# Rank phase: edge payload interleaved in pairs, column masks moved to PSUM as 32-bit words and split in two halves

A Trainium2 kernel in raw Bass, reviewed for correctness before it was run.

## The reference

~~~python
import numpy as np
import jax
import jax.numpy as jnp
def _softmax(x, axis=-1):
    return jax.nn.softmax(x, axis=axis)
def _gelu(x):
    return jax.nn.gelu(x, approximate=True)
def _silu(x):
    return jax.nn.silu(x)
def _sigmoid(x):
    return jax.nn.sigmoid(x)
def _layernorm(x, axis=-1, eps=1e-05):
    m = jnp.mean(x, axis=axis, keepdims=True)
    v = jnp.var(x, axis=axis, keepdims=True)
    return (x - m) / jnp.sqrt(v + eps)
def _scatter_add(tgt, idx, src, axis=0):
    return tgt.at[idx].add(src)
def _segment_sum(src, seg, n):
    return jax.ops.segment_sum(src, seg, n)
kernel_name = 'mk_gps_d1_gnn_r16_dc8996'
def setup_inputs(seed: int=0):
    np.random.seed(seed)
    _w = jnp.asarray
    def _rec_inputs():
        import jax
        import jax.numpy as jnp
        _gk = jax.random.key(seed)
        x = -0.0002117 + 1 * jax.random.normal(jax.random.fold_in(_gk, 1), (6250, 256), jnp.float32)
        src = jax.random.randint(jax.random.fold_in(_gk, 2), (100000,), 0, 6250, jnp.int32)
        dst = jax.random.randint(jax.random.fold_in(_gk, 3), (100000,), 0, 6250, jnp.int32)
        _o = jnp.argsort(dst, stable=True)
        src = src[_o]
        dst = dst[_o]
        edge_weight = jax.random.uniform(jax.random.fold_in(_gk, 12), (100000,), jnp.float32, 0.0, 1)
        return (x, src, dst, edge_weight)
    x, src, dst, edge_weight = _rec_inputs()
    def _L0_gnn_setup():
        import jax, jax.numpy as jnp
        import numpy as np
        N_NODES = 6250
        N_EDGES = 200000
        D_IN = 256
        D_OUT = 256
        key = jax.random.key(seed)
        k1, k2, k3, k4, k5, k6 = jax.random.split(key, 6)
        x = jax.random.normal(k1, (N_NODES, D_IN), dtype=jnp.float32)
        edge_row = jax.random.randint(k2, (N_EDGES,), 0, N_NODES, dtype=jnp.int32)
        edge_col = jax.random.randint(k3, (N_EDGES,), 0, N_NODES, dtype=jnp.int32)
        edge_val = jax.random.uniform(k4, (N_EDGES,), dtype=jnp.float32)
        bound = 1.0 / np.sqrt(D_IN)
        W = jax.random.uniform(k5, (D_OUT, D_IN), minval=-bound, maxval=bound, dtype=jnp.float32)
        b = jax.random.uniform(k6, (D_OUT,), minval=-bound, maxval=bound, dtype=jnp.float32)
        return {'x': x, 'edge_row': edge_row, 'edge_col': edge_col, 'edge_val': edge_val, 'W': W, 'b': b}
    _L0_gnn_all = _L0_gnn_setup()
    _L0_gnn_in = {k: v for k, v in _L0_gnn_all.items() if k in ('W', 'b')}
    del _L0_gnn_all
    def _L0_mix_setup():
        import jax, jax.numpy as jnp
        import numpy as np
        NUM_HEADS = 8
        key = jax.random.key(seed)
        ks = jax.random.split(key, 5)
        B, N, C = (8, 1024, 256)
        x = jax.random.normal(ks[0], (B, N, C), dtype=jnp.float32)
        Wq = jax.random.normal(ks[1], (C, C), dtype=jnp.float32) * 0.02
        Wkv = jax.random.normal(ks[2], (2 * C, C), dtype=jnp.float32) * 0.02
        Wproj = jax.random.normal(ks[3], (C, C), dtype=jnp.float32) * 0.02
        bproj = jnp.zeros((C,), dtype=jnp.float32)
        return {'x': x, 'Wq': Wq, 'Wkv': Wkv, 'Wproj': Wproj, 'bproj': bproj}
    _L0_mix_all = _L0_mix_setup()
    _L0_mix_in = {k: v for k, v in _L0_mix_all.items() if k in ('Wq', 'Wkv', 'Wproj', 'bproj')}
    del _L0_mix_all
    def _L0_ffn_setup():
        import jax, jax.numpy as jnp
        import numpy as np
        B, S, D, H, E, K = (8, 512, 256, 1024, 8, 2)
        key = jax.random.key(seed)
        ks = jax.random.split(key, 7)
        s_in = 1.0 / np.sqrt(D)
        s_hid = 1.0 / np.sqrt(H)
        return {'x': jax.random.normal(ks[0], (B, S, D), dtype=jnp.float32), 'Wg': jax.random.uniform(ks[1], (E, D), jnp.float32, -s_in, s_in), 'bg': jax.random.uniform(ks[2], (E,), jnp.float32, -s_in, s_in), 'W1': jax.random.uniform(ks[3], (E, H, D), jnp.float32, -s_in, s_in), 'b1': jax.random.uniform(ks[4], (E, H), jnp.float32, -s_in, s_in), 'W2': jax.random.uniform(ks[5], (E, D, H), jnp.float32, -s_hid, s_hid), 'b2': jax.random.uniform(ks[6], (E, D), jnp.float32, -s_hid, s_hid)}
    _L0_ffn_all = _L0_ffn_setup()
    _L0_ffn_in = {k: v for k, v in _L0_ffn_all.items() if k in ('Wg', 'bg', 'W1', 'b1', 'W2', 'b2')}
    del _L0_ffn_all
    return {'x': x, 'src': src, 'dst': dst, 'edge_weight': edge_weight, 'L0_gnn_W': _L0_gnn_in['W'], 'L0_gnn_b': _L0_gnn_in['b'], 'L0_mix_Wq': _L0_mix_in['Wq'], 'L0_mix_Wkv': _L0_mix_in['Wkv'], 'L0_mix_Wproj': _L0_mix_in['Wproj'], 'L0_mix_bproj': _L0_mix_in['bproj'], 'L0_ffn_Wg': _L0_ffn_in['Wg'], 'L0_ffn_bg': _L0_ffn_in['bg'], 'L0_ffn_W1': _L0_ffn_in['W1'], 'L0_ffn_b1': _L0_ffn_in['b1'], 'L0_ffn_W2': _L0_ffn_in['W2'], 'L0_ffn_b2': _L0_ffn_in['b2']}
def reference(x, src, dst, edge_weight, L0_gnn_W, L0_gnn_b, L0_mix_Wq, L0_mix_Wkv, L0_mix_Wproj, L0_mix_bproj, L0_ffn_Wg, L0_ffn_bg, L0_ffn_W1, L0_ffn_b1, L0_ffn_W2, L0_ffn_b2):
    import jax
    import jax.numpy as jnp
    def _L0_gnn_ref(x, edge_row, edge_col, edge_val, W, b):
        import jax, jax.numpy as jnp
        import numpy as np
        N_NODES = 6250
        N_EDGES = 200000
        D_IN = 256
        D_OUT = 256
        gathered = edge_val[:, None] * x[edge_col]
        agg = jax.ops.segment_sum(gathered, edge_row, num_segments=N_NODES)
        return jnp.einsum('nd,od->no', agg, W) + b
    def _L0_mix_ref(x, Wq, Wkv, Wproj, bproj):
        import jax, jax.numpy as jnp
        import numpy as np
        NUM_HEADS = 8
        B, N, C = x.shape
        h = NUM_HEADS
        d = C // h
        q = jnp.einsum('bnc,oc->bno', x, Wq).reshape(B, N, h, d).transpose(0, 2, 1, 3)
        kv = jnp.einsum('bnc,oc->bno', x, Wkv).reshape(B, N, 2, h, d)
        k = kv[:, :, 0].transpose(0, 2, 1, 3)
        v = kv[:, :, 1].transpose(0, 2, 1, 3)
        q = jax.nn.elu(q) + 1.0
        k = jax.nn.elu(k) + 1.0
        k_sum = k.sum(axis=2)
        D_inv = 1.0 / jnp.maximum(jnp.einsum('bhnd,bhd->bhn', q, k_sum), 1e-06)
        context = jnp.einsum('bhnd,bhne->bhde', k, v)
        attn = jnp.einsum('bhnd,bhde->bhne', q, context) * D_inv[..., None]
        out = attn.transpose(0, 2, 1, 3).reshape(B, N, C)
        out = jnp.einsum('bnc,oc->bno', out, Wproj) + bproj
        return out
    def _L0_ffn_ref(x, Wg, bg, W1, b1, W2, b2):
        import jax, jax.numpy as jnp
        import numpy as np
        B, S, D, H, E, K = (8, 512, 256, 1024, 8, 2)
        gate_scores = jnp.einsum('bsd,ed->bse', x, Wg) + bg
        topk_scores, topk_idx = jax.lax.top_k(gate_scores, K)
        topk_probs = jax.nn.softmax(topk_scores, axis=-1)
        combine = jnp.sum(topk_probs[..., None] * jax.nn.one_hot(topk_idx, E, dtype=x.dtype), axis=-2)
        out = jnp.zeros_like(x)
        for e in range(E):
            h = jax.nn.relu(jnp.einsum('bsd,hd->bsh', x, W1[e]) + b1[e])
            y = jnp.einsum('bsh,dh->bsd', h, W2[e]) + b2[e]
            out = out + combine[..., e:e + 1] * y
        return out
    xn = _layernorm(x, axis=-1)
    x = x + _L0_gnn_ref(xn, src, dst, edge_weight, L0_gnn_W, L0_gnn_b) + _L0_mix_ref(xn[None], L0_mix_Wq, L0_mix_Wkv, L0_mix_Wproj, L0_mix_bproj)[0]
    x = x + _L0_ffn_ref(_layernorm(x, axis=-1)[None], L0_ffn_Wg, L0_ffn_bg, L0_ffn_W1, L0_ffn_b1, L0_ffn_W2, L0_ffn_b2)[0]
    return x
_drawn_inputs = setup_inputs
def setup_inputs(seed=0):
    import zlib
    import numpy as np
    out = dict(_drawn_inputs(seed))
    spreads = {'L0_mix_bproj': (0.0, 0.1)}
    factors = {'L0_mix_Wq': 8.0,
     'L0_mix_Wkv': 8.0,
     'L0_mix_Wproj': 8.0,
     'L0_ffn_bg': 2.765,
     'L0_ffn_b1': 8.0,
     'L0_ffn_b2': 7.214}
    for name, (base, spread) in spreads.items():
        noise = np.random.default_rng([zlib.crc32(name.encode()), seed]).standard_normal(out[name].shape)
        drawn = base * np.exp(spread * noise) if base else spread * noise
        out[name] = jnp.asarray(drawn.astype(out[name].dtype))
    for name, factor in factors.items():
        out[name] = (out[name] * factor).astype(out[name].dtype)
    return out
~~~

## The kernel before

This version passed the check below.

Parts that the change does not touch are left out, as marked.

~~~python
import numpy as np
import concourse.bass as bass
from concourse import mybir
from contextlib import ExitStack
F32, F16, I32, U32, U16 = (mybir.dt.float32, mybir.dt.float16, mybir.dt.int32, mybir.dt.uint32, mybir.dt.uint16)
ALU = mybir.AluOpType
ACT = mybir.ActivationFunctionType
AX = mybir.AxisListType
P = 128
N, D = 6250, 256
NT = -(-N // P)
TAIL = N - (NT - 1) * P
NP = NT * P
BR = 2 * P
NB = -(-N // BR)
E = 100000
EF = E // P
ER = E - EF * P
GT, NG = 28, 28
EC = GT * NG
RUN, SC, PC = 8, 32, 4
KG, RPT = SC // RUN, P // RUN
RUNS = (E + NG * NB * (RUN - 1)) // RUN
ETM = (RUNS + NB * (RPT - 1)) // RPT
UG, RB, HG, OG, BG, LEAD = 12, 8, 6, 5, 3, 5
GAIN = 6
ET = -(-ETM // (2 * UG)) * 2 * UG
assert EC > EF and GT * P + NB * (RUN - 1) <= SC * P and 4 * BR <= 2048
NE, H, TOP = 8, 1024, 2
MT = (TOP * N + NE * (P - 1)) // P
HB = H // P
DH = D // P
HEAD = 32
EPS = 1e-5
DEN_MIN = 1e-6
MISC = 3776
REC = 2440
CH = DH * NE * H // 1024
ROW = 2 * D + 2 * NE
# ... lines 40 to 72 left out
def build(nc, A, out):
    ctx = ExitStack()
    with ctx:
        c = Core()
        c.sem = nc.alloc_semaphore
        sb = lambda name, n, dt=F32: ctx.enter_context(nc.sbuf_tensor(name, [P, n], dt))
# ... lines 79 to 94 left out
        ps = ctx.enter_context(nc.psum_tensor("ps", [P, 8 * 512], F32))
        c.bank = [ps[:, 512 * i:512 * i + 512] for i in range(8)]
        c.wide = [ps[:, 1024 * i:1024 * i + 1024] for i in range(4)]
        wide16 = c.big[:, :].bitcast(F16)
# ... lines 99 to 102 left out
        dram = lambda name, shape, dt=F32: nc.dram_tensor(name, shape, dt).ap()
        c.rec_d = dram("rec_d", (ET * RPT + NG * KG * P, RUN * PC), F16)
        c.blk_d = dram("blk_d", (1, ET), I32)
        c.z_d = dram("z_d", (NP, 2 * D), F16)
# ... lines 107 to 116 left out
def rank(nc, c, A):
    big, misc, rec = Arena(c.big, 32768), Arena(c.misc, MISC), Arena(c.rec, REC)
    rec.t = c.rec[:, :].bitcast(F32)
    hots = big.take(NB * EC, F16)
    onehot = matrix(hots, NB, EC)
    pick1 = matrix(big.take(NB * P, F16), NB, P)
    band = big.take(5 * P, F16)
    before_f, differ = big.take(P), big.take(P)
    mask, upto, base = (big.take(EC) for _ in range(3))
    place = c.pos[:, 0:EC].bitcast(F32)
    hi16, blk16 = (big.take(EC, F16) for _ in range(2))
    lo16 = blk16
    blk_i, low_i, high_i = (big.take(EC, I32) for _ in range(3))
    int1, int2, int3 = (a.bitcast(I32) for a in (mask, upto, base))
    KR = SC * P // RUN
    kio = big.take(KR, F16)
    ind_v, ind_g = ([big.take(KR, F16) for _ in range(2)] for _ in range(2))
    number = big.take(64)
    dummies, first_run, fresh_runs, runs_before, delta, ones = (big.take(NG) for _ in range(6))
    runs_i = big.take(2 * NG, I32)
    inreal, tiles_f, end = (big.take(2) for _ in range(3))
    tiles_i = big.take(2, I32)
    dd16 = matrix(big.take(2 * NG, F16), NG, 2)
    few = big.take(2, F16)
    zeros = big.take(P * PC // 2)
    ones_row = big.take(P)
    most2, clamp, s_f, both = (big.take(4) for _ in range(4))
    bits = big.take(2, I32)
    eps = big.take(2)
    src, dst, wgt = (big.take(EC, I32) for _ in range(3))
    pieces = big.take(PC * EC * 2, F16).rearrange("p (k n a) -> p k n a", k=PC, a=2)
    pairs = pieces.bitcast(I32)[:, :, :, 0]
    slot_no = matrix(big.take(P * GT, F16), P, GT)
    col_no = big.take(SC, F16)
    junk = [matrix(big.take(D), 1, D) for _ in range(4)]
    ring = Arena(c.big, 32768)
    slot_hot = [matrix(ring.take(P * GT, F16), P, GT) for _ in range(2)]
    col_hot = [matrix(ring.take(SC * GT, F16), GT, SC) for _ in range(2)]
    prod = [ring.take(PC * SC * GT, F16).rearrange("p (n k c) -> p n k c", k=PC, c=SC) for _ in range(2)]
    masks = [ring.take(SC * GT, U16) for _ in range(2)]
    assert ring.at <= NB * EC // 2
    prod32 = [p.bitcast(I32) for p in prod]
    tile_no = rec.take(ET)
    started = rec.take(ET, F16)
    blk_row = rec.take(ET, I32)
    kconst, shifted = misc.take(NG * KG), misc.take(NG * KG)
    slot16, col16 = (misc.take(EC, F16) for _ in range(2))
    to = misc.take(NG * KG, I32)
    what = [misc.take(SC * PC, F16) for _ in range(4)]
    less, var, std, rstd, nbias = (misc.take(NT) for _ in range(5))
    wz = matrix(misc.take(DH * D), DH, D)
    xn = [misc.take(D) for _ in range(2)]
    zo = [misc.take(2 * D, F16) for _ in range(2)]
    xT = [matrix(misc.take(D), DH, P) for _ in range(2)]
    counts, row = c.wide[0], c.wide[1]
    prefix = [c.wide[u] for u in (1, 2, 0)]
    firsts, begins, diffs = c.bank[4][:, 0:NG], c.bank[4][:, 64:65], c.bank[4][:, 128:128 + NG]
    sort_ps = [c.bank[u][:, 0:PC * SC] for u in range(2)]
    tr_ps = [c.bank[4 + u][:, 0:D] for u in range(2)]
    z_ps = [c.bank[6 + u][:, 0:D] for u in range(2)]
    dest_at = matrix(c.bank[6][:, 0:2 * NG * KG], NG * KG, 2)
    Z = NT // (NG // 4)
    share = lambda i: range(i // 4 * Z + i % 4 * 2, i // 4 * Z + min(i % 4 * 2 + 2, Z))
    XC = 7
    HALF, EARLY = NT // 2, 26
    def passed(e, sem, m):
        if m >= 2:
            e.wait_ge(sem, m - 1)
    def stored(e, sems, m):
        if m >= 2:
            e.wait_ge(sems[m % 2], 16 * (m // 2))
    S = lambda name: c.sem("rank_" + name)
    s_src, s_load, s_wz, s_blank, s_out, s_spread = map(S, ("src", "load", "wz", "blank", "out", "spread"))
    s_x = [S(f"x{k}") for k in range(XC)]
    s_sum, s_sq, s_pick, s_started = map(S, ("sum", "square", "pick", "started"))
    s_preset, s_x0, s_zero, s_g, s_c, s_k, s_cast = map(S, ("preset", "xzero", "zero", "gpsimd", "vector", "consts", "cast"))
    s_hot, s_cnt, s_runs, s_sta, s_end, s_row, s_blkrow, s_delta, s_diff, s_base = map(S, (
        "hot", "counts", "runs", "starts", "end", "row", "blkrow", "delta", "diff", "base"))
    s_pre, s_pos, s_ind, s_indg, s_dest, s_to, s_low, s_int, s_piece = map(S, (
        "prefix", "pos", "ind", "ind_gpsimd", "dest", "to", "low", "ints", "pieces"))
    s_std, s_norm, s_xn, s_tr, s_xt, s_z, s_zh, s_zo = map(S, ("std", "norm", "xn", "tr", "xt", "z", "zhigh", "zo"))
    s_max, s_mt, s_mr, s_mb, s_scale, s_whi, s_wlo = map(S, ("max", "most_t", "most_r", "most_b", "scale", "whigh", "wlow"))
    s_zs, s_xs = [S("zstore0"), S("zstore1")], [S("xstore0"), S("xstore1")]
    s_col, s_mask, s_hots, s_prod, s_sorted, s_what = map(S, ("colhot", "colmask", "slothot", "prod", "sorted", "what"))
    s_sc = [S(f"scatter{u}") for u in range(4)]
    cols = [(0, 512), (512, EC)]
    one = lambda a: a.rearrange("p (a t) -> p a t", a=1)
    twice = lambda a: a.rearrange("p (n a) -> p n a", a=1).to_broadcast([P, EC, 2])
    grouped = lambda a: matrix(a, NG, GT)
    last = NT - 1
    ON_GPSIMD = [g for g in range(NG) if g % 7 in (1, 3, 5)]
    ON_VECTOR = [g for g in range(NG) if g not in ON_GPSIMD]
    reach_at = [2 + g * 22 // NG for g in range(NG)]
    with nc.Block(no_gpsimd_drain=True) as block:
        @block.sync
        def _(e):
            def edges_in(t, a, sem):
                e.dma_start(t[:, 0:EF], a[0:EF * P].rearrange("(p t) -> p t", p=P)).then_inc(sem, 16)
                if sem is s_src:
                    e.wait_ge(s_preset, 3)
                e.dma_start(t[0:ER, EF:EF + 1], a[EF * P:E].rearrange("(p t) -> p t", t=1)).then_inc(sem, 16)
            edges_in(src, A["src"], s_src)
            edges_in(wgt, A["edge_weight"].bitcast(I32), s_load)
            edges_in(dst, A["dst"], s_load)
            e.dma_start(wz, A["gnn_wT"]).then_inc(s_wz, 16)
# ... lines 222 to 250 left out
        def _(e):
            g = Chain(e, s_g)
            iota = lambda t, pattern, base=0, by=0: g.add(e.iota(
                t, pattern=pattern, base=base, channel_multiplier=by, allow_small_or_imprecise_dtypes=True))
            select = lambda out, t, op, base, pattern, by, fill=0.0: e.affine_select(
# ... lines 256 to 297 left out
            def scatter(i):
                e.wait_ge(s_what, i + 1)
                for n in range(KG):
                    k = i * KG + n
# ... lines 302 to 309 left out
        def _(e):
            v = Chain(e, s_c)
            e.memset(src[:, EF:EC], NP + P).then_inc(s_preset, 1)
            e.memset(dst[:, EF:EC], 0).then_inc(s_preset, 1)
            e.memset(wgt[:, EF:EC], 0).then_inc(s_preset, 1)
            e.memset(c.acc[:, last * D:], 0.0).then_inc(s_x0, 1)
            e.memset(zeros, 0.0).then_inc(s_zero, 1)
# ... lines 317 to 329 left out
            e.wait_ge(s_load, 64)
            e.tensor_reduce(most2[:, 0:1], wgt.bitcast(F32), AX.X, ALU.max, apply_absolute_value=True).then_inc(s_max, 1)
            e.wait_ge(s_cnt, 1)
            v.link(e.tensor_tensor_scan(upto, mask, counts[:, 0:EC], 0.0, ALU.mult, ALU.add))
# ... lines 334 to 346 left out
            v.add(e.tensor_tensor(end[:, 0:1], begins, tiles_f[:, 0:1], ALU.add))
            v.link(e.tensor_scalar(end[:, 1:2], begins, float(RPT), None, ALU.mult))
            e.nop().then_inc(s_end, 1)
            v.link(e.scalar_tensor_tensor(out=delta, in0=runs_before, scalar=end[:, 1:2], in1=first_run,
                                          op0=ALU.add, op1=ALU.subtract))
            e.wait_ge(s_k, 8)
            e.scalar_tensor_tensor(out=delta, in0=delta, scalar=inreal[:, 0:1], in1=dummies,
                                   op0=ALU.mult, op1=ALU.add).then_inc(s_delta, 1)
            e.tensor_copy(c.before, before_f).then_inc(s_cast, 1)
            v.link(e.scalar_tensor_tensor(out=grouped(base), in0=first_run.rearrange("p (g a) -> p g a", a=1).to_broadcast([P, NG, GT]),
                                          scalar=float(RUN), in1=grouped(base), op0=ALU.mult, op1=ALU.add))
            v.link(e.tensor_copy(hi16, base))
            v.add(e.tensor_tensor(lo16, base, hi16, ALU.subtract))
            e.wait_ge(s_diff, 1)
            v.link(e.tensor_copy(dd16[:, :, 0], diffs))
            v.add(e.tensor_tensor(dd16[:, :, 1], diffs, dd16[:, :, 0], ALU.subtract))
            v.sync()
            e.nop().then_inc(s_base, 1)
            def gains(n):
# ... lines 366 to 369 left out
                elif n == 1:
                    e.wait_ge(s_mt, 1)
                    v.link(e.tensor_reduce(clamp[0:2, 0:1], c.bank[7][0:2, 0:P], AX.X, ALU.max))
                    v.link(e.tensor_scalar(clamp[0:2, 0:1], clamp[0:2, 0:1], 2.0 ** -60, 2.0 ** 60, ALU.max, ALU.min))
                    v.link(e.tensor_scalar(bits[0:2, 0:1], clamp[0:2, 0:1].bitcast(I32), 0x7F800000, None, ALU.bitwise_and))
                    v.add(e.tensor_scalar(s_f[0:2, 0:1].bitcast(I32), bits[0:2, 0:1], -1.0, (254.0 + GAIN) * 2 ** 23, ALU.mult, ALU.add))
                    v.link(e.tensor_scalar(s_f[0:2, 1:2].bitcast(I32), bits[0:2, 0:1], GAIN * 2 ** 23, None, ALU.subtract))
                    v.add(e.tensor_scalar(both[0:2, 0:2], c.ident[0:2, 0:2], s_f[0:2, 0:1], None, ALU.mult))
                    e.tensor_scalar(both[0:2, 2:4], c.ident[0:2, 0:2], s_f[0:2, 1:2], None, ALU.mult).then_inc(s_mr, 1)
                else:
                    e.wait_ge(s_mb, 1)
                    v.add(e.tensor_copy(c.gscale, c.bank[7][:, 256:258]))
                    v.link(e.tensor_copy(both, c.bank[7][:, 256:260]))
                    e.tensor_tensor(c.gain, both[:, 2:3], both[:, 3:4], ALU.mult).then_inc(s_scale, 1)
            def moments(n):
                part = slice(0, HALF) if n == 0 else slice(HALF, NT)
                e.wait_ge(s_std, n + 1)
                v.link(e.reciprocal(rstd[:, part], std[:, part]))
                e.scalar_tensor_tensor(out=nbias[:, part], in0=less[:, part], scalar=16.0, in1=rstd[:, part],
                                       op0=ALU.mult, op1=ALU.mult).then_inc(s_norm, 1)
            def whole(n):
                if n == 0:
                    e.tensor_scalar(int3, dst, 3, None, ALU.bitwise_and).then_inc(s_low, 1)
                elif n == 1:
                    e.wait_ge(s_low, 1)
                    e.scalar_tensor_tensor(out=pieces[:, 1, :, :], in0=twice(int3), scalar=float(BR), in1=twice(low_i),
                                           op0=ALU.mult, op1=ALU.add).then_inc(s_int, 1)
                elif n == 2:
                    e.tensor_scalar(high_i, dst, 2, None, ALU.logical_shift_right).then_inc(s_int, 1)
                else:
                    e.wait_ge(s_whi, 1)
                    e.scalar_tensor_tensor(out=pieces[:, 3, :, :], in0=twice(wgt.bitcast(F32)), scalar=c.gscale[:, 0:1],
                                           in1=pieces[:, 2, :, :], op0=ALU.mult, op1=ALU.subtract).then_inc(s_wlo, 1)
            def indicate(n):
                k = ON_VECTOR.index(n)
                if k >= 2:
                    e.wait_ge(s_dest, ON_VECTOR[k - 2] + 1)
                e.tensor_scalar(ind_v[k % 2], kio, first_run[:, n:n + 1], None, ALU.is_ge).then_inc(s_ind, 1)
            e.wait_ge(s_g, 15)
            for b in range(NB):
                e.wait_ge(s_pre, b + 1)
                e.copy_predicated(place, onehot[:, b, :].bitcast(U16), prefix[b % 3][:, 0:EC]).then_inc(s_pos, 1)
                if b in (0, 2, 4):
                    gains(b // 2)
                if b in (5, 6, 7, 12):
                    whole((5, 6, 7, 12).index(b))
                if b == 18:
                    moments(0)
# ... lines 418 to 422 left out
            v.add(e.tensor_scalar(blk_i, int1, 10, None, ALU.logical_shift_right))
            v.add(e.tensor_scalar(int2, int1, RUN - 1, None, ALU.bitwise_and))
            e.wait_ge(s_int, 1)
            v.link(e.tensor_scalar(int3, int1, 3, P - 1, ALU.logical_shift_right, ALU.bitwise_and))
            v.add(e.scalar_tensor_tensor(out=col16, in0=blk_i, scalar=float(RUN), in1=int2, op0=ALU.mult, op1=ALU.add))
            v.link(e.tensor_copy(slot16, int3))
            e.wait_ge(s_piece, 1)
            e.wait_ge(s_wlo, 1)
            def column(i):
                across = lambda a: a.rearrange("p (n a) -> p n a", a=1)
                e.tensor_tensor(col_hot[i % 2], one(col_no).to_broadcast([P, GT, SC]),
                                across(col16[:, i * GT:(i + 1) * GT]).to_broadcast([P, GT, SC]), ALU.is_equal).then_inc(s_col, 1)
            def hot(i):
                u = i % 2
                if i >= 2:
                    e.wait_ge(s_sorted, i - 1)
                edges = slice(i * GT, (i + 1) * GT)
                e.tensor_tensor(slot_hot[u], slot_no, one(slot16[:, edges]).to_broadcast([P, P, GT]), ALU.is_equal).then_inc(s_hots, 1)
                if i == 0:
                    e.wait_ge(s_dest, NG)
                    v.link(e.tensor_tensor(shifted, dest_at[:, :, 0], kconst, ALU.add))
                    e.tensor_tensor(to, dest_at[:, :, 1], shifted, ALU.add).then_inc(s_to, 1)
                if i == 8:
                    moments(1)
                e.wait_ge(s_mask, i + 1)
                e.tensor_tensor(prod32[u], masks[u].bitcast(I32).rearrange("p (n k c) -> p n k c", n=GT, k=1).to_broadcast([P, GT, PC, SC // 2]),
                                pairs[:, :, edges].rearrange("p k (n c) -> p n k c", c=1).to_broadcast([P, GT, PC, SC // 2]),
                                ALU.bitwise_and).then_inc(s_prod, 1)
                if i < NG - 1:
                    column(i + 1)
                for m in share(i):
                    e.wait_ge(s_zh, m + 1)
                    e.scalar_tensor_tensor(out=zo[m % 2][:, D:2 * D], in0=z_ps[m % 2], scalar=c.gscale[:, 1:2],
                                           in1=zo[m % 2][:, 0:D], op0=ALU.mult, op1=ALU.subtract).then_inc(s_zo, 1)
            column(0)
            for i in range(NG):
                hot(i)
        @block.scalar
        def _(e):
            e.wait_ge(s_k, 2)
            e.copy(pick1, c.ident[:, 0:NB].rearrange("p (t a) -> p t a", a=1).to_broadcast([P, NB, P])).then_inc(s_pick, 1)
            root = 1.0 / 16.0
            def total(t):
                if t >= 2:
                    e.wait_ge(s_sum, t - 1)
                e.activation(junk[t % 2], c.acc3[:, t:t + 1, :], ACT.Copy, scale=-root / D, accum_out=less[:, t:t + 1]).then_inc(s_sum, 1)
            def square(t):
                e.wait_ge(s_sum, t + 1)
                if t >= 2:
                    e.wait_ge(s_sq, t - 1)
                e.activation(junk[2 + t % 2], c.acc3[:, t:t + 1, :], ACT.Square, bias=less[:, t:t + 1], scale=root,
                             accum_out=var[:, t:t + 1]).then_inc(s_sq, 1)
            def deviation(n):
                part = slice(0, HALF) if n == 0 else slice(HALF, NT)
                e.wait_ge(s_sq, NT if n else HALF)
                e.activation(std[:, part], var[:, part], ACT.Sqrt, bias=eps[:, 0:1]).then_inc(s_std, 1)
            e.wait_ge(s_c, 1)
            for k in range(XC // 2 + 1):
                e.wait_ge(s_x[k], 16)
                n = range(k * XC, min(k * XC + XC, HALF))
                for t in n:
                    total(t)
                for t in n:
                    square(t)
            deviation(0)
            e.wait_ge(s_scale, 1)
            e.activation(pieces[:, 2, :, :], twice(wgt.bitcast(F32)), ACT.Copy, scale=c.gscale[:, 0:1]).then_inc(s_whi, 1)
            e.wait_ge(s_int, 2)
            e.copy(pieces[:, 0, :, :], twice(high_i)).then_inc(s_piece, 1)
            def norm(m):
                if m in (0, HALF):
                    e.wait_ge(s_norm, 2 if m else 1)
                passed(e, s_tr, m)
                e.activation(xn[m % 2], c.acc3[:, m:m + 1, :], ACT.Identity, bias=nbias[:, m:m + 1],
                             scale=rstd[:, m:m + 1]).then_inc(s_xn, 1)
            def turned(m):
                e.wait_ge(s_tr, m + 1)
                passed(e, s_z, m)
                stored(e, s_xs, m)
                e.copy(xT[m % 2], matrix(tr_ps[m % 2], DH, P)).then_inc(s_xt, 1)
            def high(m):
                e.wait_ge(s_z, m + 1)
                stored(e, s_zs, m)
                e.activation(zo[m % 2][:, 0:D], z_ps[m % 2], ACT.Copy, scale=c.gscale[:, 1:2]).then_inc(s_zh, 1)
            rest = [(f, t) for k in range(XC // 2, XC) for f in (total, square) for t in range(max(HALF, k * XC), k * XC + XC)]
            e.wait_ge(s_x[XC - 1], 32)
            for k in range(XC // 2 + 1, XC - 1):
                e.wait_ge(s_x[k], 16)
            for f, t in rest[:EARLY]:
                f(t)
            for m in share(0):
                norm(m)
            def mask(i):
                e.wait_ge(s_col, i + 1)
                if i >= 2:
                    e.wait_ge(s_prod, i - 1)
                e.activation(matrix(masks[i % 2], GT, SC), col_hot[i % 2], ACT.Copy, scale=65535.0).then_inc(s_mask, 1)
            e.wait_ge(s_row, 1)
            e.activation(blk_row[0:1, :], row[0:1, 0:ET], ACT.Copy, scale=float(BR * D // P)).then_inc(s_blkrow, 1)
            mask(0)
            def evict(i):
                e.wait_ge(s_sorted, i + 1)
                if i >= 4:
                    e.wait_ge(s_sc[i % 4], 16 * KG * (i // 4))
                e.copy(what[i % 4].rearrange("p (c k) -> p c k", k=PC),
                       matrix(sort_ps[i % 2], PC, SC).rearrange("p k c -> p c k")).then_inc(s_what, 1)
            def sorting(i):
                for m in share(i):
                    turned(m)
                for m in share(i):
                    high(m)
                if i < NG - 1:
                    for m in share(i + 1):
                        norm(m)
                    mask(i + 1)
                for f, t in rest[EARLY + i * 6:EARLY + i * 6 + 6]:
                    f(t)
                evict(i)
                if EARLY + i * 6 < len(rest) <= EARLY + i * 6 + 6:
                    deviation(1)
            for i in range(NG):
                sorting(i)
        @block.tensor
        def _(e):
# ... lines 547 to 599 left out
            for b in range(NB):
                places(b)
                if b == 1:
                    e.wait_ge(s_max, 2)
                    e.transpose(c.bank[7][0:2, 0:P], most2[:, 0:2], c.ident).then_inc(s_mt, 1)
                if b == 3:
                    e.wait_ge(s_mr, 1)
                    e.matmul(c.bank[7][:, 256:260], ones_row[0:2, :], both[0:2, :], start=True, stop=True).then_inc(s_mb, 1)
                for g in range(NG):
                    if reach_at[g] == b:
                        reach(g)
            e.wait_ge(s_pos, NB)
            e.wait_ge(s_started, 1)
            e.matmul(row[0:1, 0:512], few[:, 0:1], started[:, 0:512], start=True, stop=True)
            e.matmul(row[0:1, 512:ET], few[:, 0:1], started[:, 512:ET], start=True, stop=True).then_inc(s_row, 1)
            e.wait_ge(s_to, 1)
            def gather(i):
                u = i % 2
                e.wait_ge(s_prod, i + 1)
                e.wait_ge(s_hots, i + 1)
                if i >= 2:
                    e.wait_ge(s_what, i - 1)
                for n in range(GT):
                    l = e.matmul(matrix(sort_ps[u], PC, SC), slot_hot[u][:, :, n], prod[u][:, n, :, :],
                                 start=n == 0, stop=n == GT - 1)
                l.then_inc(s_sorted, 1)
            def sorting(i):
                for m in share(i):
                    turn(m)
                for m in share(i):
                    z(m)
                gather(i)
            for i in range(NG):
                sorting(i)
class Step:
    def __init__(self, j, u, more=True):
        self.j, self.u, self.more, self.i = j, u, more, j * 2 + u
        self.zero = isinstance(j, int) and j == u == 0
        self.fresh = isinstance(j, int) and j == 0
    def next(self):
# ... lines 640 to 644 left out
def paired(e, steps, body, chain=None, per=0):
# ... lines 646 to 655 left out
    body(Step(steps // 2, 0, False))
def edges(c):
    return matrix(c.rec[:, 0:2 * ET].bitcast(F16), ET, 4)
def collect(nc, c):
    misc = Arena(c.big, 32768)
    TR = -(-ET // P)
    loaded = [misc.take(P * PC, F16) for _ in range(TR)]
    q_i, dst_i = (misc.take(ET, I32) for _ in range(2))
    parts = [c.bank[k][:, :].bitcast(F16)[:, 0:ET] for k in range(PC)]
    S = lambda name: c.sem("collect_" + name)
    s_load, s_blk, s_tr, s_v, s_q, s_w = map(S, ("load", "blk", "tr", "vector", "q", "w"))
    marks = edges(c)
    with nc.Block(no_gpsimd_drain=True) as block:
        @block.sync
# ... lines 670 to 685 left out
        def _(e):
            e.wait_ge(s_tr, 1)
            e.copy(q_i, parts[1]).then_inc(s_q, 1)
            for k in (2, 3):
                e.wait_ge(s_tr, k + 1)
                e.copy(marks[:, :, k], parts[k]).then_inc(s_w, 1)
        @block.vector
        def _(e):
# ... lines 694 to 703 left out
def graph(nc, c, A):
# ... lines 705 to 712 left out
    CW, CN = 512, 32
# ... lines 714 to 737 left out
    FB, AB, GAP = 4 * B0, NT + 6, 6
# ... lines 739 to 751 left out
    S = lambda name: c.sem("graph_" + name)
# ... lines 753 to 778 left out
    with nc.Block(no_gpsimd_drain=True) as block:
# ... lines 780 to 857 left out
        def _(e):
            def fetch(q):
                u = q % 3
                if q >= 3:
                    e.wait_ge(s_mm, (q - 2) * UG)
                e.copy(idx[u], marks.bitcast(U16)[:, part_of(q * UG, UG), 0]).then_inc(s_idx, 1)
                e.copy(near[u], marks[:, part_of(q * UG, UG), 1:4]).then_inc(s_near, 1)
            def weigh(j, t):
                n = j * (2 * UG) + t
                wait(e, s_same, n + 1)
                wait(e, s_mm, n - HG + 1)
                for half in range(2):
                    e.activation(hot[n % HG][:, half, :], same[n % OG], ACT.Copy,
                                 scale=near[n // UG % 3][:, t % UG, 1 + half:2 + half]).then_inc(s_hot, 1)
            def features(h, k, s):
                u = 1 - h % 2
                if k == 2 and live(s - 1):
                    e.wait_ge(s_k, s)
                    e.activation(turned[u], k_ps[u], ACT.Relu, scale=-1.0).then_inc(s_kr, 1)
                if k == 3 and live(s - 1):
                    e.wait_ge(s_kr, s)
                    wait(e, s_kf, s - 2)
                    e.activation(ex[u], turned[u], ACT.Exp, scale=-1.0).then_inc(s_ke, 1)
                if k == 4 and live(s - 1):
                    o = vo[(s - 1) % 3]
                    e.wait_ge(s_vz, s)
                    wait(e, s_ctx, s - 3)
                    if isinstance(s, int) and s == NT:
                        for m in range(DH):
                            e.copy(o[:, m, P:P + 1], c.valid).then_inc(s_vend, 1)
                        e.activation(o[:, :, 0:P], matrix(v_ps[u], DH, P), ACT.Copy, scale=c.valid).then_inc(s_vo, 1)
                    else:
                        e.copy(o[:, :, 0:P], matrix(v_ps[u], DH, P)).then_inc(s_vo, 1)
            def attention(h, k, b):
                u = 1 - h % 2
                flat_q = lambda a: a.rearrange("p a b -> p (a b)")
                if k == 2 and live(b - 1):
                    e.wait_ge(s_q, b)
                    e.activation(turned[u], flat_q(q_ps[u]), ACT.Relu, scale=-1.0).then_inc(s_qr, 1)
                if k == 3 and live(b - 1):
                    e.wait_ge(s_qr, b)
                    if isinstance(b, int) and b <= 2:
                        e.wait_ge(s_kf, NT)
                    else:
                        e.wait_ge(s_qf, b - 2)
                    e.activation(ex[u], turned[u], ACT.Exp, scale=-1.0).then_inc(s_qe, 1)
                if k == 5 and live(b - 5):
                    e.wait_ge(s_tr, b - 4)
                    wait(e, s_pj, b - 6)
                    e.copy(aT[(b - 5) % 2], matrix(tr_ps, DH, P)).then_inc(s_aT, 1)
            def weights(layer, m):
                if layer == 0 and m == 0:
# ... lines 910 to 917 left out
                e.activation(weight(layer, 0, m), unsplit(layer, m), ACT.Copy,
                             scale=c.scale[:, layer:layer + 1]).then_inc(s_hi, 1)
            def turn(j, at):
                for t in range(tiles_of(at)):
# ... lines 922 to 944 left out
        def _(e):
# ... lines 946 to 1031 left out
            def weights(layer, m):
                e.wait_ge(s_hi, m + 1 + CN * layer)
                e.scalar_tensor_tensor(out=weight(layer, 1, m), in0=unsplit(layer, m), scalar=c.scale[:, layer:layer + 1],
                                       in1=weight(layer, 0, m), op0=ALU.mult, op1=ALU.subtract).then_inc(s_lo, 1)
            def turn(j, at):
                _, starts = nc.values_load_multi_w_load_instructions(
# ... lines 1038 to 1167 left out
def route(nc, c, A):
# ... lines 1169 to 1183 left out
    XB, TB, GB, LIFT = 3, 6, 7, 2048.0
# ... lines 1185 to 1190 left out
    S = lambda name: c.sem("route_" + name)
# ... lines 1192 to 1200 left out
    with nc.Block(no_gpsimd_drain=True) as block:
# ... lines 1202 to 1211 left out
        def _(e):
# ... lines 1213 to 1238 left out
            def norm(i):
                if i >= XB:
                    e.wait_ge(s_lo, i - XB + 1)
                e.tensor_scalar(xn[i % XB], c.acc3[:, i:i + 1, :], mean[:, i:i + 1], rstd[:, i:i + 1],
                                ALU.subtract, ALU.mult).then_inc(s_xn, 1)
            def score(g):
                e.wait_ge(s_gate, g * GB + GB)
# ... lines 1246 to 1250 left out
            AHEAD, MORE = 10, 4
# ... lines 1252 to 1279 left out
        def _(e):
# ... lines 1281 to 1286 left out
            for i in range(NT):
                e.wait_ge(s_hi, i + 1)
                e.tensor_tensor(tok[i % TB][:, D:2 * D], xn[i % XB], tok[i % TB][:, 0:D], ALU.subtract).then_inc(s_lo, 1)
        @block.scalar
        def _(e):
# ... lines 1292 to 1298 left out
            def high(i):
                e.wait_ge(s_xn, i + 1)
                if i >= TB:
                    e.wait_ge(s_st[i % TB], 16 * (i // TB))
                    e.wait_ge(s_tr, i - TB + 1)
                e.copy(tok[i % TB][:, 0:D], xn[i % XB]).then_inc(s_hi, 1)
            def turned_copy(i):
                e.wait_ge(s_tr, i + 1)
                if i >= 2:
                    e.wait_ge(s_gate, i - 1)
                e.copy(xT[i % 2], tr_ps[i % 2]).then_inc(s_xt, 1)
            EARLY = 4
            e.wait_ge(s_w, 32)
            e.copy(wg16[:, :, 0:NE], wg).then_inc(s_wh, 1)
            deviation(0)
            for i in range(NT + 2):
# ... lines 1315 to 1378 left out
    with nc.Block(no_gpsimd_drain=True) as block:
# ... lines 1380 to 1388 left out
        def _(e):
# ... lines 1390 to 1397 left out
            for k in range(TOP):
# ... lines 1399 to 1403 left out
                if k == 0:
                    v.link(e.scalar_tensor_tensor(out=scores, in0=hot[0], scalar=-3e38, in1=scores, op0=ALU.mult, op1=ALU.add))
            e.tensor_tensor(gap, best[1], best[0], ALU.subtract).then_inc(s_gap, 1)
            for k in range(TOP):
                v.add(e.tensor_scalar(hot[k][:, NT - 1, :], hot[k][:, NT - 1, :], c.valid, None, ALU.mult))
            v.sync()
            e.tensor_tensor(turned(mask16), hot[0], hot[1], ALU.add).then_inc(s_mask, 1)
            e.wait_ge(s_ex, 1)
            v.link(e.tensor_scalar(total, ex, 1.0, None, ALU.add))
# ... lines 1413 to 1445 left out
        def _(e):
            e.wait_ge(s_mask, 1)
            e.wait_ge(s_c, 1)
            e.matmul(flat(above), c.before, flat(mask16), start=True, stop=True)
            e.matmul(flat(sums), ones16, flat(mask16), start=True, stop=True).then_inc(s_cnt, 1)
    GR = NT // GB
# ... lines 1452 to 1458 left out
    MW = MT + MT % 2
# ... lines 1460 to 1530 left out
def experts(nc, c, A):
# ... lines 1532 to 1543 left out
    S = lambda name: c.sem("experts_" + name)
    s_b, s_bias, s_bx, s_tr, s_xt, s_h, s_relu, s_high, s_low, s_out, s_y2, s_y = map(S, (
        "b1", "bias", "b1_x", "tr", "xt", "h", "relu", "high", "low", "out", "y2", "y"))
    AHEAD, LAG = 6, HB + HB // 2
# ... lines 1548 to 1553 left out
    KNOWN = 8
# ... lines 1555 to 1567 left out
    def first(e, i, x, m):
# ... lines 1569 to 1571 left out
        if i >= 2 and m % half == 0:
            e.wait_ge(s_relu, 2 * i - 3 + m // half)
        o = h_ps[u][:, m, :]
        for h in range(DH):
# ... lines 1576 to 1581 left out
    def second(e, i, x, m):
        u = i % 2
        if m % half == 0:
            e.wait_ge(s_low, 2 * i + 1 + m // half)
        if m == 0 and i >= 2:
            e.wait_ge(s_t, i - 1)
# ... lines 1588 to 1595 left out
    def relu(e, i, x):
        u = i % 2
        e.wait_ge(s_p, i + 1)
        if i >= 4:
            e.wait_ge(s_y, i - 3)
        e.copy(weight[i % 4], shares[u][:, bass.ds(x, 1)]).then_inc(s_wt, 1)
        e.copy(b1x[u], b1[:, bass.ds(x * HB, HB)]).then_inc(s_bx, 1)
        e.wait_ge(s_bx, i + 1)
        for n in range(2):
# ... lines 1605 to 1610 left out
    def result(e, i):
        u = i % 2
        e.wait_ge(s_t, i + 1)
        if i >= 2:
            e.wait_ge(s_ys[u], 16 * (i // 2))
        e.activation(y[u], y2[u], ACT.Copy, scale=weight[i % 4]).then_inc(s_y, 1)
    def total(e, i, x):
        u = i % 2
# ... lines 1619 to 1626 left out
    with nc.Block(no_gpsimd_drain=True) as block:
        @block.sync
        def _(e):
            e.dma_start(b1, A["b1T"]).then_inc(s_b, 16)
            e.dma_start(b2, A["b2"].rearrange("(a e) d -> a (e d)", a=1).to_broadcast([P, NE * D])).then_inc(s_b2, 16)
            e.wait_ge(s_b2, 16)
        @block.gpsimd
# ... lines 1634 to 1656 left out
        def _(e):
            e.wait_ge(s_b, 16)
            e.activation(b1, b1, ACT.Copy, scale=c.scale[:, 0:1]).then_inc(s_bias, 1)
            e.wait_ge(s_bias, 1)
            def step(i):
                u = i % 2
                e.wait_ge(s_tr, i + 1)
                if i >= 2:
                    e.wait_ge(s_h, 2 * i - 2)
                e.copy(xT[u], tr_ps[u]).then_inc(s_xt, 1)
                e.copy(shares[u], xs[u][:, 2 * D:ROW].bitcast(F32)).then_inc(s_p, 1)
            for i in range(MT + 1):
                if i < MT:
# ... lines 1670 to 1679 left out
        def _(e):
            def split(i, n):
# ... lines 1682 to 1687 left out
                e.wait_ge(s_high, 2 * i + 1 + n)
                e.tensor_tensor(low[u][:, part, :], hidden[:, part, :], high[u][:, part, :], ALU.subtract).then_inc(s_low, 1)
            e.wait_ge(s_b2, 16)
            for i in range(MT + 2):
# ... lines 1692 to 1715 left out
_INS = ["x", "src", "dst", "edge_weight", "gnn_wT", "gnn_b", "q_wT", "kv_wT", "proj_wT", "proj_b",
        "gate_wT", "gate_b", "w1T", "b1T", "w2T", "b2"]
def kernel(**inputs):
# ... lines 1719 to 1735 left out
    for name in _INS:
        arrays["in_" + name] = _np.ascontiguousarray(lay[name])
        args[name] = nc.dram_tensor("in_" + name, lay[name].shape, _mybir.dt.from_np(lay[name].dtype),
                                    kind="ExternalInput").ap()
    out = nc.dram_tensor("out0", (N, D), F32, kind="ExternalOutput").ap()
# ... lines 1741 to 1743 left out
~~~

## The change

The sort step of `rank` selects each edge's four half-precision payload pieces with a bitwise AND. The change stores the four pieces of an edge side by side, so that two pieces form one 32-bit word and need no duplicated copy. The column mask becomes a full 32-bit word of 0 or -1, written by ScalarE into PSUM banks 2 and 3, one half of the group per bank. VectorE and TensorE then work half a group at a time, and the eviction restores the old piece order.

~~~diff
--- before.py
+++ after.py
@@ -143,20 +143,20 @@
     most2, clamp, s_f, both = (big.take(4) for _ in range(4))
     bits = big.take(2, I32)
     eps = big.take(2)
     src, dst, wgt = (big.take(EC, I32) for _ in range(3))
-    pieces = big.take(PC * EC * 2, F16).rearrange("p (k n a) -> p k n a", k=PC, a=2)
-    pairs = pieces.bitcast(I32)[:, :, :, 0]
+    payload = big.take(PC * EC, F16)
+    pieces = matrix(payload, EC, PC)
+    pairs = matrix(payload.bitcast(I32), EC, PC // 2)
     slot_no = matrix(big.take(P * GT, F16), P, GT)
     col_no = big.take(SC, F16)
     junk = [matrix(big.take(D), 1, D) for _ in range(4)]
     ring = Arena(c.big, 32768)
     slot_hot = [matrix(ring.take(P * GT, F16), P, GT) for _ in range(2)]
     col_hot = [matrix(ring.take(SC * GT, F16), GT, SC) for _ in range(2)]
-    prod = [ring.take(PC * SC * GT, F16).rearrange("p (n k c) -> p n k c", k=PC, c=SC) for _ in range(2)]
-    masks = [ring.take(SC * GT, U16) for _ in range(2)]
+    prod = [matrix(ring.take(PC * SC * GT, F16), GT, PC * SC) for _ in range(2)]
     assert ring.at <= NB * EC // 2
-    prod32 = [p.bitcast(I32) for p in prod]
+    prod32 = [p.bitcast(I32).rearrange("p n (k c) -> p n k c", c=SC) for p in prod]
     tile_no = rec.take(ET)
     started = rec.take(ET, F16)
     blk_row = rec.take(ET, I32)
     kconst, shifted = misc.take(NG * KG), misc.take(NG * KG)
@@ -171,8 +171,10 @@
     counts, row = c.wide[0], c.wide[1]
     prefix = [c.wide[u] for u in (1, 2, 0)]
     firsts, begins, diffs = c.bank[4][:, 0:NG], c.bank[4][:, 64:65], c.bank[4][:, 128:128 + NG]
     sort_ps = [c.bank[u][:, 0:PC * SC] for u in range(2)]
+    HT = GT // 2
+    masks = [matrix(c.bank[2 + h][:, 0:HT * SC].bitcast(I32), HT, SC) for h in range(2)]
     tr_ps = [c.bank[4 + u][:, 0:D] for u in range(2)]
     z_ps = [c.bank[6 + u][:, 0:D] for u in range(2)]
     dest_at = matrix(c.bank[6][:, 0:2 * NG * KG], NG * KG, 2)
     Z = NT // (NG // 4)
@@ -200,9 +202,8 @@
     s_col, s_mask, s_hots, s_prod, s_sorted, s_what = map(S, ("colhot", "colmask", "slothot", "prod", "sorted", "what"))
     s_sc = [S(f"scatter{u}") for u in range(4)]
     cols = [(0, 512), (512, EC)]
     one = lambda a: a.rearrange("p (a t) -> p a t", a=1)
-    twice = lambda a: a.rearrange("p (n a) -> p n a", a=1).to_broadcast([P, EC, 2])
     grouped = lambda a: matrix(a, NG, GT)
     last = NT - 1
     ON_GPSIMD = [g for g in range(NG) if g % 7 in (1, 3, 5)]
     ON_VECTOR = [g for g in range(NG) if g not in ON_GPSIMD]
@@ -391,16 +392,16 @@
                 if n == 0:
                     e.tensor_scalar(int3, dst, 3, None, ALU.bitwise_and).then_inc(s_low, 1)
                 elif n == 1:
                     e.wait_ge(s_low, 1)
-                    e.scalar_tensor_tensor(out=pieces[:, 1, :, :], in0=twice(int3), scalar=float(BR), in1=twice(low_i),
+                    e.scalar_tensor_tensor(out=pieces[:, :, 1], in0=int3, scalar=float(BR), in1=low_i,
                                            op0=ALU.mult, op1=ALU.add).then_inc(s_int, 1)
                 elif n == 2:
                     e.tensor_scalar(high_i, dst, 2, None, ALU.logical_shift_right).then_inc(s_int, 1)
                 else:
                     e.wait_ge(s_whi, 1)
-                    e.scalar_tensor_tensor(out=pieces[:, 3, :, :], in0=twice(wgt.bitcast(F32)), scalar=c.gscale[:, 0:1],
-                                           in1=pieces[:, 2, :, :], op0=ALU.mult, op1=ALU.subtract).then_inc(s_wlo, 1)
+                    e.scalar_tensor_tensor(out=pieces[:, :, 3], in0=wgt.bitcast(F32), scalar=c.gscale[:, 0:1],
+                                           in1=pieces[:, :, 2], op0=ALU.mult, op1=ALU.subtract).then_inc(s_wlo, 1)
             def indicate(n):
                 k = ON_VECTOR.index(n)
                 if k >= 2:
                     e.wait_ge(s_dest, ON_VECTOR[k - 2] + 1)
@@ -443,12 +444,15 @@
                     v.link(e.tensor_tensor(shifted, dest_at[:, :, 0], kconst, ALU.add))
                     e.tensor_tensor(to, dest_at[:, :, 1], shifted, ALU.add).then_inc(s_to, 1)
                 if i == 8:
                     moments(1)
-                e.wait_ge(s_mask, i + 1)
-                e.tensor_tensor(prod32[u], masks[u].bitcast(I32).rearrange("p (n k c) -> p n k c", n=GT, k=1).to_broadcast([P, GT, PC, SC // 2]),
-                                pairs[:, :, edges].rearrange("p k (n c) -> p n k c", c=1).to_broadcast([P, GT, PC, SC // 2]),
-                                ALU.bitwise_and).then_inc(s_prod, 1)
+                for h in range(2):
+                    e.wait_ge(s_mask, 2 * i + h + 1)
+                    half = slice(i * GT + h * HT, i * GT + (h + 1) * HT)
+                    e.tensor_tensor(prod32[u][:, h * HT:(h + 1) * HT, :, :],
+                                    masks[h].rearrange("p n (k c) -> p n k c", k=1).to_broadcast([P, HT, PC // 2, SC]),
+                                    pairs[:, half, :].rearrange("p n (k c) -> p n k c", c=1).to_broadcast([P, HT, PC // 2, SC]),
+                                    ALU.bitwise_and).then_inc(s_prod, 1)
                 if i < NG - 1:
                     column(i + 1)
                 for m in share(i):
                     e.wait_ge(s_zh, m + 1)
@@ -485,11 +489,11 @@
                 for t in n:
                     square(t)
             deviation(0)
             e.wait_ge(s_scale, 1)
-            e.activation(pieces[:, 2, :, :], twice(wgt.bitcast(F32)), ACT.Copy, scale=c.gscale[:, 0:1]).then_inc(s_whi, 1)
+            e.activation(pieces[:, :, 2], wgt.bitcast(F32), ACT.Copy, scale=c.gscale[:, 0:1]).then_inc(s_whi, 1)
             e.wait_ge(s_int, 2)
-            e.copy(pieces[:, 0, :, :], twice(high_i)).then_inc(s_piece, 1)
+            e.copy(pieces[:, :, 0], high_i).then_inc(s_piece, 1)
             def norm(m):
                 if m in (0, HALF):
                     e.wait_ge(s_norm, 2 if m else 1)
                 passed(e, s_tr, m)
@@ -513,20 +517,21 @@
             for m in share(0):
                 norm(m)
             def mask(i):
                 e.wait_ge(s_col, i + 1)
-                if i >= 2:
-                    e.wait_ge(s_prod, i - 1)
-                e.activation(matrix(masks[i % 2], GT, SC), col_hot[i % 2], ACT.Copy, scale=65535.0).then_inc(s_mask, 1)
+                for h in range(2):
+                    if i >= 1:
+                        e.wait_ge(s_prod, 2 * i + h - 1)
+                    e.activation(masks[h], col_hot[i % 2][:, h * HT:(h + 1) * HT, :], ACT.Copy, scale=-1.0).then_inc(s_mask, 1)
             e.wait_ge(s_row, 1)
             e.activation(blk_row[0:1, :], row[0:1, 0:ET], ACT.Copy, scale=float(BR * D // P)).then_inc(s_blkrow, 1)
             mask(0)
             def evict(i):
                 e.wait_ge(s_sorted, i + 1)
                 if i >= 4:
                     e.wait_ge(s_sc[i % 4], 16 * KG * (i // 4))
-                e.copy(what[i % 4].rearrange("p (c k) -> p c k", k=PC),
-                       matrix(sort_ps[i % 2], PC, SC).rearrange("p k c -> p c k")).then_inc(s_what, 1)
+                e.copy(what[i % 4].rearrange("p (c k a) -> p c k a", k=PC // 2, a=2),
+                       sort_ps[i % 2].rearrange("p (k c a) -> p c k a", k=PC // 2, a=2)).then_inc(s_what, 1)
             def sorting(i):
                 for m in share(i):
                     turned(m)
                 for m in share(i):
@@ -614,15 +619,15 @@
             e.matmul(row[0:1, 512:ET], few[:, 0:1], started[:, 512:ET], start=True, stop=True).then_inc(s_row, 1)
             e.wait_ge(s_to, 1)
             def gather(i):
                 u = i % 2
-                e.wait_ge(s_prod, i + 1)
                 e.wait_ge(s_hots, i + 1)
                 if i >= 2:
                     e.wait_ge(s_what, i - 1)
                 for n in range(GT):
-                    l = e.matmul(matrix(sort_ps[u], PC, SC), slot_hot[u][:, :, n], prod[u][:, n, :, :],
-                                 start=n == 0, stop=n == GT - 1)
+                    if n % HT == 0:
+                        e.wait_ge(s_prod, 2 * i + n // HT + 1)
+                    l = e.matmul(sort_ps[u], slot_hot[u][:, :, n], prod[u][:, n, :], start=n == 0, stop=n == GT - 1)
                 l.then_inc(s_sorted, 1)
             def sorting(i):
                 for m in share(i):
                     turn(m)
~~~

## The check

The check is the build for the chip, then a run in the instruction-level simulator with its race detector on. The run must end, and the outputs must be finite and agree with the reference within bounds. The ways it can end:

A. it passes
B. a data race: two accesses to the same memory (SBUF, PSUM or DRAM) that nothing orders, a PSUM bank conflict among them
C. a semaphore race: a wait that different increments can meet, or an increment or clear that is not ordered with a wait and can change what the wait sees
D. deadlock or hang: instructions wait on each other for ever, whether the build finds the cycle, the simulator stops, or the run times out
E. NaN or inf turns up in an output or on the way
F. wrong values: finite, but they differ from the reference by more than the check allows
G. a read of memory that was never written or still holds another tile's data, or an access out of bounds
H. the build refuses the kernel: no space, an operand or instruction that the hardware rules do not allow, or a check of the builder such as low-precision accumulation
I. the chip stops the program with an error

## The review, before the run

**Layout.** `payload` is `[EC, PC]`, so int32 word k of an edge holds pieces 2k (low half) and 2k+1 (high half). `prod32[u]` is `[GT, 2, 32]` words, which in fp16 is column order (k c a) with a=2. The matmul takes the 128 contiguous values `prod[u][:, n, :]`, and `sort_ps` carries the same order. `evict` reads `(k c a)` as `c k a` and writes `(c k a)`, so piece 2k+a of column c lands at c·4+2k+a. That is the old `(c k)` order that the scatter expects.

**Mask value.** `col_hot` holds 0 or 1 and `scale=-1.0` gives 0 or -1.0. As int32 these are 0 and 0xFFFFFFFF, so the AND keeps or clears both halves. The PSUM write is 4 bytes wide, as the Trainium skill's "PSUM — Partial Sum Buffer" page requires. The AND has one PSUM and one SBUF input, within that page's limit of one PSUM tensor input.

**Space.** HT·SC = 14·32 = 448 columns, under 512. The ring now takes 3584 + 896 + 3584 = 8064 words against 9800. `payload` is half the old size.

**Counts.** `s_mask` and `s_prod` both rise by two per group.
- Product (i,h) waits `2 * i + h + 1`, which is mask (i,h).
- Mask (i,h) waits `s_prod >= 2i+h-1`, which is exactly product (i-1,h), the last reader of that bank.
- `gather` waits 2i+1 at n=0 and 2i+2 at n=14.

No visible use of the old counts remains.

**Deadlock.** Mask (i+1) already waited for `column(i + 1)`, which VectorE issues after both products of group i. The single mask buffer therefore adds no new edge. `gather` needs only values that come earlier in the other engines' streams.

**SBUF reuse.** `prod[u]` is rewritten after `s_sorted >= i-1`. PE reads the first half while VectorE writes the disjoint second half. `col_hot[(i+1)%2]` is rewritten after `s_mask >= 2i+2`, well past its reader mask(i-1).

**Banks 2 and 3.** They also hold `prefix[0]` and `row`. The last prefix, b=24, uses `wide[1]`. PE waits `s_pos, NB` before the row matmuls, and ScalarE waits `s_row`. Afterwards PE touches only banks 0, 1, 4, 5, 6 and 7. ScalarE writing one mask bank while VectorE reads the other is not a collision, and the same bank is ordered by `s_prod` and `s_mask`.

**Interleaved writers.** `pieces[:, :, 1]` (VectorE) and `pieces[:, :, 2]` (ScalarE) are unordered, as are pieces 3 and 0. Their bytes are disjoint. Within one word the writers are ordered: piece 0 waits `s_int, 2` and piece 3 waits `s_whi`. A checker using bounding ranges would object, but `collect` already has ScalarE write `marks[:, :, 2]` and `[:, :, 3]` in the same stride-4 form, with the other columns apparently written by VectorE. The products run after `s_piece` and `s_wlo`.

**Shapes.** The products have three free dimensions as before. The eviction input has three, with steps 2, 64 and 1. The piece values and the fp32 accumulation are unchanged.

**Least trusted place.** ScalarE reads `row[0:1, 0:ET]` (ET = 864, banks 2 and 3) into `blk_row`. It then runs `mask(0)`, which overwrites those columns on partition 0. `mask(0)` waits only for `s_col`, not `s_blkrow`, so nothing but ScalarE's program order separates read and write. An in-order engine makes write-after-read safe. The older code does sometimes wait on its own engine, as in `e.wait_ge(s_int, 1)` before `int3` is rewritten. Yet in the printed lines VectorE does not wait on its own `s_pos` between the repeated `copy_predicated(place, ...)` writes, and that version passed. Those writes are also a harder case than this one.

Chances: A 0.81, B 0.09, C 0.01, D 0.02, E 0.01, F 0.03, G 0.01, H 0.02, I 0.00.

Forecast: A

## The result

The version failed with a data race.

~~~text
RaceCondition: Single-core race (core 0)
WRITE(ps) without proper synchronization with prior op READ(ps) which is Activation instruction #81, but this WRITE is only synchronized with Activation instructions through #76.
Prior Instruction I-1447 : ACT Activation wait:S[rank_row]>=1 out=[dt.int32@rec_set+1296:[[2440, 1], [1, 864]]] in=[dt.float32@ps_set+1024:[[4096, 1], [1, 864]], 0, 512, 0] func=ActivationFunctionType.Copy  update:S[rank_blkrow]++1
Current Instruction I-1449 : ACT Activation wait:S[rank_colhot]>=1 out=[dt.int32@ps_set+1024:[[4096, 128], [1, 448]]] in=[dt.float16@big_set+7168:[[65536, 128], [1, 448]], 0, -1, 0] func=ActivationFunctionType.Copy  update:S[rank_colmask]++1
~~~

## The repair

A later version passed the same check. Against the failing version:

~~~diff
--- before.py
+++ after.py
@@ -518,18 +518,19 @@
                 norm(m)
             def mask(i):
                 e.wait_ge(s_col, i + 1)
                 for h in range(2):
                     if i >= 1:
                         e.wait_ge(s_prod, 2 * i + h - 1)
                     e.activation(masks[h], col_hot[i % 2][:, h * HT:(h + 1) * HT, :], ACT.Copy, scale=-1.0).then_inc(s_mask, 1)
             e.wait_ge(s_row, 1)
             e.activation(blk_row[0:1, :], row[0:1, 0:ET], ACT.Copy, scale=float(BR * D // P)).then_inc(s_blkrow, 1)
+            e.wait_ge(s_blkrow, 1)
             mask(0)
             def evict(i):
                 e.wait_ge(s_sorted, i + 1)
                 if i >= 4:
                     e.wait_ge(s_sc[i % 4], 16 * KG * (i // 4))
                 e.copy(what[i % 4].rearrange("p (c k a) -> p c k a", k=PC // 2, a=2),
                        sort_ps[i % 2].rearrange("p (k c a) -> p c k a", k=PC // 2, a=2)).then_inc(s_what, 1)
             def sorting(i):
                 for m in share(i):
~~~

## Why

**The two accesses.** `row` is `c.wide[1]`, which is PSUM columns 1024 to 2047, or banks 2 and 3. ScalarE reads it here:

`e.activation(blk_row[0:1, :], row[0:1, 0:ET], ACT.Copy, scale=float(BR * D // P)).then_inc(s_blkrow, 1)`

This is the tool's prior READ: `ps_set+1024`, one partition, 864 columns. The change placed the masks in the same two banks:

`masks = [matrix(c.bank[2 + h][:, 0:HT * SC].bitcast(I32), HT, SC) for h in range(2)]`

The next Activation on ScalarE is `mask(0)`, h = 0. It writes 128 partitions by 448 columns from 1024, and it is the reported WRITE. The two overlap on partition 0, columns 1024 to 1471. Before the change the masks lay in the SBUF ring, so this pair did not exist.

**What stands between them.** `mask(0)` executes only `e.wait_ge(s_col, 1)`. The `s_prod` wait is under `if i >= 1`. The increment of `s_col` comes from VectorE's `column(0)`. The ScalarE results VectorE has waited for by then, in the printed lines, go no further than the copy that raises `s_piece`. The read increments `s_blkrow`, and ScalarE does not wait on it before `mask(0)`. Only program order on one engine is left, and the detector did not accept that for this read and write.

**The numbers 81 and 76.** The ScalarE body of `rank` is printed whole. NT is 49 and HALF is 24. Counting from 1:
- `pick1` is #1.
- 24 totals and 24 squares are #2 to #49.
- `deviation(0)` is #50, piece 2 is #51, piece 0 is #52.
- `rest[:EARLY]` is #53 to #78. It is 4 + 4 for t = 24 to 27, 7 + 7 for t = 28 to 34, then totals 35 to 38.
- `norm(0)` and `norm(1)` are #79 and #80.
- The `blk_row` Activation is #81, as the message says.

The highest ScalarE completion that ScalarE itself has waited for comes from `total(38)`: `e.wait_ge(s_sum, t - 1)` is `s_sum >= 37`, so totals 0 to 36 are done. `total(36)` is #76, the message's second number. The read lies five instructions beyond anything known to be complete.

**The repair.** Its one added line is `e.wait_ge(s_blkrow, 1)` before `mask(0)`. The `blk_row` Activation raises `s_blkrow` when it completes, so the read is finished before either half of the mask is written. The h = 1 write (bank 3, columns 1536 to 1983) meets the same read on columns 1536 to 1887, and the same wait covers it. Later masks follow in the same stream and also wait on `s_prod`. This is a real completion order, not a way around the check. Nothing else changed and the check passed, so the new layout, the counts of two per group and the changed eviction order needed no correction.

**Not settled.** No run shows why the detector accepts the successive `copy_predicated(place, ...)` writes. The lines that may order them are left out. Nor does any run show whether the values were wrong, since the race report ended the run.

## On a chip

Nothing shown establishes harm on a chip. The skill page "VectorE: DVE Perf Modes" measures stale data for same-engine read-after-write without a semaphore, but no page measures a ScalarE write after a ScalarE read. "ScalarE: Activation LUTs" gives about 93 ns of overlap between back-to-back ACTIVATEs, roughly the last 112 of the 864 columns read, and those lie in bank 3 while the first mask writes bank 2, so by that arithmetic wrong values look unlikely.

## The review in hindsight

The review found the exact pair under its least trusted place: `blk_row` reading banks 2 and 3, `mask(0)` overwriting them, and no wait on `s_blkrow`. It then dismissed the pair with "An in-order engine makes write-after-read safe." That is a statement about hardware, while the check includes a race detector, and whether the detector accepts one engine's program order was assumed.

The printed code argued against the assumption. The review itself cited VectorE's `e.wait_ge(s_int, 1)` before `int3` is rewritten. `s_int` reaches 1 through VectorE's own read of `int3`, so that is a same-engine write-after-read with an explicit wait, the very pattern missing here. ScalarE also waits on its own `s_sum` and `s_sq` before it reuses `junk`.

Against this the review set `copy_predicated(place, ...)`, calling it "a harder case". That is write-after-write, and its ordering may run through lines that are left out, so it proved nothing about this pair. Counting completed ScalarE work, which stops at `total(36)`, would have shown the read to be uncovered. The letter should have been B.

## What to carry to other kernels

When a buffer moves to memory that another value used earlier, list the last accesses to the old value on each engine and find the wait or drain that covers the completion of each, even where one shares an engine with the new writer (two TensorE matmuls of one row tile, which complete in program order, apart). The detector in this check did not take ScalarE's program order as ordering a PSUM read before the next instruction's PSUM write. The first trip of a reuse loop deserves its own look: a guard such as `if i >= 1` skips the wait exactly where the previous tenant is someone else.
